# A change to a kernel

A Trainium2 kernel in raw Bass for eight cores. Each change is traced through the code before it is run; then its result is given, and at the end why.

## The inputs

From the reference program:

~~~python
kernel_name = 'mk_seq_postln_d1_jaxref_1024_7bf56a'
~~~

The reference program's inputs, by name, type and shape, before any split over the cores:

~~~text
L0_attn_h: float32 [8, 4096, 1024]
L0_attn_W_dkv: float32 [1024, 128]
L0_attn_b_dkv: float32 [128]
L0_attn_W_dq: float32 [1024, 128]
L0_attn_b_dq: float32 [128]
L0_attn_W_uk: float32 [128, 768]
L0_attn_b_uk: float32 [768]
L0_attn_W_uv: float32 [128, 1024]
L0_attn_b_uv: float32 [1024]
L0_attn_W_uq: float32 [128, 768]
L0_attn_b_uq: float32 [768]
L0_attn_W_qr: float32 [128, 256]
L0_attn_b_qr: float32 [256]
L0_attn_W_kr: float32 [1024, 256]
L0_attn_b_kr: float32 [256]
L0_attn_W_o: float32 [1024, 1024]
L0_attn_b_o: float32 [1024]
L0_ffn_kernel: float32 [1024, 1024]
L0_ffn_bias: float32 [1024]
L0_ffn_a: float32 [1024, 16]
L0_ffn_b: float32 [16, 1024]
~~~

## The kernel

This version passes the check below. Parts that the changes do not touch are left out, as marked.

~~~python
import numpy as np
import ml_dtypes
import concourse.bass as bass
import concourse.mybir as mybir
from concourse.bass_utils import run_bass_kernel_spmd
from contextlib import ExitStack
F32 = mybir.dt.float32
BF16 = mybir.dt.bfloat16
AF = mybir.ActivationFunctionType
ALU = mybir.AluOpType
AX = mybir.AxisListType
bfdt = ml_dtypes.bfloat16
D = 1024
H = 16
NP = H // 2
RANK = 16
MAGIC = 12582912.0
def _host_layout(inp, S):
# ... lines 19 to 54 left out
    cosT = np.zeros((128, S), f32)
    sinT = np.zeros((128, S), f32)
    for h in range(16):
        for j in range(8):
            r = 16 * j + h
            cosT[r] = cos4[:, j % 4]
            sinT[r] = (-sin4[:, j % 4]) if j < 4 else sin4[:, j % 4]
    bpad = np.zeros((128, 1024), f32)
    bpad[0:16] = np.asarray(inp["L0_ffn_b"], f32)
    return dict(
        Wq_cat=Wq_cat, bq_cat=bq_cat, Wk_cat=Wk_cat, bk_cat=bk_cat,
        Wqr_jm=Wqr_jm, bqr_jm=bqr_jm, Wkr_jm=Wkr_jm, bkr_jm=bkr_jm,
        cosT=cosT.astype(bfdt), sinT=sinT.astype(bfdt), bpad=bpad,
# ... lines 68 to 73 left out
        W_dkv=np.asarray(inp["L0_attn_W_dkv"], f32),
        W_dq=np.asarray(inp["L0_attn_W_dq"], f32),
        W_uv=np.asarray(inp["L0_attn_W_uv"], f32),
        W_o=np.asarray(inp["L0_attn_W_o"], f32),
        W_ffn=np.asarray(inp["L0_ffn_kernel"], f32),
        a_l=np.asarray(inp["L0_ffn_a"], f32),
# ... lines 80 to 87 stand in the diff
    "ld_x0", "ld_x1", "st_x0", "st_x1", "st_out0", "st_out1",
    "ld_xe0", "ld_xe1", "ld_xe2", "ld_xe3", "st_end",
    "init", "bias_in", "x1b_done", "bias_e",
    "mm_ckv", "mm_cq", "mm_kr", "mm_kn", "mm_v", "s_done", "pv_done", "mm_misc",
    "mm_oe", "tr_e", "mm_ze", "mm_fe",
    "ev_ckv", "ev_cq", "ev_kr", "ev_kn", "exp_done", "ln_rstd", "x1b_e", "x1t_e", "fin_e", "lnr_e",
    "rope_k", "ev_v", "rope_q", "ev_misc", "den_free", "rec_done", "nrm_done", "ln_dve",
    "wj_free", "wq1", "wqz", "wscl", "add_e", "bn_e", "mv_e", "x1_e", "z_e", "nb_e",
)
def build_program(S):
    NQT = S // 512
    NKC = S // 128
    NSP = S // 512
    NPAIR = NQT * NP
    NG = NPAIR * NKC
    TU = NP * NKC
    LAST = NQT - 1
    nc = bass.Bass("TRN2", target_bir_lowering=False)
    dr = {}
    def din(name, shape, dt=F32):
        dr[name] = nc.dram_tensor(name, list(shape), dt, kind="ExternalInput").ap()
    din("h", (S, D))
# ... lines 110 to 134 left out
    def scratch(name, shape, dt):
        return nc.dram_tensor(name, list(shape), dt, kind="Internal").ap()
    rotk_scr = scratch("rotk_scr", [256, S], BF16)
    rotq_scr = scratch("rotq_scr", [256, 1024], BF16)
    cq_scr = scratch("cq_scr", [128, S], BF16)
# ... lines 140 to 144 left out
    Ksb = sbt("Ksb", [128, NP * S], BF16)
    Vsb = sbt("Vsb", [128, NKC * 1024], BF16)
    Qsb = sbt("Qsb", [128, NP * 512], BF16)
# ... lines 148 to 152 left out
    wq_sb = sbt("wq_sb", [128, 1024], BF16)
    wqr_sb = sbt("wqr_sb", [128, 256], BF16)
    a_sb = sbt("a_sb", [128, 128], BF16)
    bpad_sb = sbt("bpad_sb", [128, 1024], BF16)
    bo_sb = sbt("bo_sb", [128, 1024], BF16)
    bf_sb = sbt("bf_sb", [128, 1024], BF16)
    ident_sb = sbt("ident_sb", [128, 128], BF16)
    ones_sb = sbt("ones_sb", [128, 32], BF16)
    cq_sb = sbt("cq_sb", [128, 512], BF16)
    cos_sb = sbt("cos_sb", [128, 512], BF16)
    sin_sb = sbt("sin_sb", [128, 512], BF16)
    qra = sbt("qra", [128, 512], BF16)
    qrs = sbt("qrs", [128, 512], BF16)
    qrc = sbt("qrc", [128, 512], BF16)
    rec = sbt("rec", [128, 256], F32)
    rbc = sbt("rbc", [128, 512], F32)
    zb_sb = sbt("zb_sb", [128, 128], BF16)
    bdkv_sb = sbt("bdkv_sb", [128, 1], F32)
    bdq_sb = sbt("bdq_sb", [128, 1], F32)
    bqc_sb = sbt("bqc_sb", [128, NP], F32)
    bkc_sb = sbt("bkc_sb", [128, NP], F32)
    bqr_sb = sbt("bqr_sb", [128, 2], F32)
    bkr_sb = sbt("bkr_sb", [128, 2], F32)
# ... lines 176 to 187 left out
    def bank(b):
        return PS[:, 512 * b:512 * (b + 1)]
# ... lines 190 to 203 left out
    hTb = (osb[:, 0:4096], osb[:, 4096:8192], wbuf[:, 0:4096], wbuf[:, 4096:8192])
    Xb = X.ap().bitcast(BF16)
    wdkv_sb, wdq_sb, wkr_sb = Xb[:, 0:1024], Xb[:, 1024:2048], Xb[:, 2048:4096]
    wk_sb, wuv_sb, buv_sb = Psb[:, 0:1024], Psb[:, 1024:2048], Psb[:, 2048:3072]
# ... lines 208 to 216 stand in the diff
    x1be = [Vsb[:, 1024 * i:1024 * (i + 1)] for i in range(4)]
# ... lines 218 to 223 stand in the diff
    for T in range(NQT):
        qt, nx = T - 1, T + 1
        tail, more = T > 0, nx < NQT
        seq = []
        if tail:
            seq.append((4, ("qp", T, 7)))
# ... lines 230 to 235 left out
        if more:
            for k in range(2):
                seq.append((106, ("qr", nx, k)))
            seq.append((112, ("qp", nx, 0)))
            seq.append((112, ("qp", nx, 1)))
        if tail:
            seq.append((114, ("tr", qt, 3)))
        if more:
            seq.append((112, ("qp", nx, 2)))
# ... lines 245 to 255 left out
        for lo, st in seq:
# ... lines 257 to 285 left out
    misc_no = {}
# ... lines 287 to 290 left out
    for p in range(NP):
        misc_no["qp", 0, p] = n_misc
        n_misc += 1
    for tm, _, st in events:
        g = int(tm) // 256 * TU + int((tm % 256) * TU / 256)
        bg_at.setdefault(min(g, NG - 1), []).append(st)
    for g in sorted(bg_at):
        for st in bg_at[g]:
            if st[0] in ("qr", "qp", "tr", "z") or (st[0], st[-1]) in (("o", 3), ("f", 4)):
                misc_no[st] = n_misc
                n_misc += 1
    def misc_of(st):
        last = {"o": 3, "f": 4}
        return misc_no[st[:4] + (last[st[0]],)] if st[0] in last else misc_no[st]
# ... lines 305 to 307 left out
    for P in range(NPAIR):
        for k, off in enumerate((1, 2, 3, 4, 5, 5, 5 + max(1, NKC // 4 - 1))):
            ep_at.setdefault(min((P + 1) * NKC + off, NG), []).append((P, k))
    with ExitStack() as ctx:
# ... lines 312 to 317 stand in the diff
        ld_wo = [sem["ld_wo%d" % c] for c in range(4)]
        ld_wf = [sem["ld_wf%d" % c] for c in range(4)]
# ... lines 320 to 324 left out
        def _(sp):
            for nm, dst in (("ident", ident_sb), ("bdkv", bdkv_sb), ("bdq", bdq_sb),
                            ("bq_cat", bqc_sb), ("bk_cat", bkc_sb),
# ... lines 328 to 349 stand in the diff
                                 ).then_inc(sem["ld_tabq"], 16)
                if st[0] == "rope":
                    sp.wait_ge(sem["ev_misc"], misc_no["qr", qt, 1] + 1)
                    sp.dma_start(out=rotq_scr[128:256, 512 * par:512 * (par + 1)],
                                 in_=qrc[:, :]).then_inc(sem["st_rqc"], 16)
                    sp.wait_ge(sem["rope_q"], 5 * qt + 5)
                    sp.dma_start(out=rotq_scr[0:128, 512 * par:512 * (par + 1)],
                                 in_=qra[:, :]).then_inc(sem["st_rqa"], 16)
                if st[0] == "qp":
                    p = st[2]
                    sp.wait_ge(sem["st_rqc"], 16 * (qt + 1))
                    sp.wait_ge(sem["st_rqa"], 16 * (qt + 1))
                    sp.wait_ge(sem["ev_misc"], misc_no[st] + 1)
                    for r0, hh in ((48, 2 * p), (112, 2 * p + 1)):
                        src = rotq_scr[:, 512 * par:512 * (par + 1)].rearrange(
                            "(b j s) c -> b j s c", b=2, j=8)[:, :, hh:hh + 1, :].rearrange(
# ... lines 366 to 399 stand in the diff
                    if P:
                        sp.wait_ge(sem["nrm_done"], P)
                    for hh in range(2):
                        for q in range(2):
                            for r in range(2):
                                sp.dma_start(
                                    out=rbc[64 * hh + 32 * r:64 * hh + 32 * (r + 1),
                                            256 * q:256 * (q + 1)],
                                    in_=rec[64 * hh + 32 * q:64 * hh + 32 * (q + 1), :]
                                ).then_inc(sem["ld_rec"], 16)
            def tail_step(st):
                if st[0] == "xl":
# ... lines 412 to 420 left out
                    if ph == 1:
                        src = dr["h"][512 * qt + 128 * sub:512 * qt + 128 * (sub + 1), :]
                    else:
                        sp.wait_ge(st_x[sub % 2], 16 * (2 * qt + sub // 2 + 1))
                        src = x1_scr[128 * sub:128 * (sub + 1), :]
                    sp.dma_start(out=Xt(n), in_=src).then_inc(ld_x[n % 2], 16)
# ... lines 427 to 436 left out
                if st[0] == "wl":
# ... lines 438 to 442 left out
                    else:
                        sp.wait_ge(sem["mm_kr"], 2 * NSP)
                        sp.wait_ge(sem["mm_cq"], NSP)
# ... lines 446 to 458 left out
            for g in range(NG + 1):
# ... lines 460 to 473 left out
                if g == xe_at:
                    sp.wait_ge(sem["s_done"], xe_at)
                    for i in range(4):
                        sp.dma_start(out=XE[i], in_=dr["h"][512 * LAST + 128 * i:
# ... lines 478 to 485 left out
            sp.wait_ge(st_out[0], 16 * 2 * LAST)
            sp.wait_ge(st_out[1], 16 * 2 * LAST)
# ... lines 488 to 517 stand in the diff
            gp.memset(eps_sb[:, :], 1e-5).then_inc(sem["init"], 1)
            gp.memset(zb_sb[:, :], 0.0).then_inc(sem["init"], 1)
            gp.memset(ones_sb[:, :], 1.0).then_inc(sem["init"], 1)
            for s in range(2, NSP):
                load_h(s)
            gp.dma_start(out=a_sb[:, :].rearrange("p (c n) -> p c n", n=RANK),
# ... lines 524 to 530 stand in the diff
                    in_=dr["W_o"][512 * half:512 * (half + 1), :].rearrange("(j p) k -> p j k", p=128)
                ).then_inc(sem["st_wo"], 16)
            gp.wait_ge(sem["rope_k"], 5 * NSP)
            gp.dma_start(out=bo_sb[:, :], in_=dr["b_o"].partition_broadcast(128)
                         ).then_inc(sem["ld_tail"], 16)
            gp.dma_start(out=bf_sb[:, :], in_=dr["b_ffn"].partition_broadcast(128)
                         ).then_inc(sem["ld_tail"], 16)
            def tail_step(st):
                if st[0] == "xl":
# ... lines 540 to 544 left out
                    gp.tensor_tensor(Xt(n), Xt(n), (bo_sb if ph == 1 else bf_sb)[:, :], op=ALU.add
                                     ).then_inc(sem["bias_in"], 1)
                if st[0] == "la":
# ... lines 548 to 551 left out
                    gp.tensor_tensor(vare[:, :], mv[:, 1:2], eps_sb[:, 0:1], op=ALU.add
# ... lines 553 to 556 left out
                if st[0] == "ap" and st[2] == 1:
# ... lines 558 to 562 left out
                    elif sub:
                        gp.wait_ge(sem["mm_misc"], misc_no["tr", qt, sub - 1] + 1)
                    else:
                        gp.wait_ge(sem["mm_misc"], misc_no["tr", qt - 1, 3] + 1)
                    gp.tensor_copy(x1b[:, :], Xt(n)).then_inc(sem["x1b_done"], 1)
                if st[0] == "wo":
                    qt, c = st[1:]
                    if qt < 0:
                        gp.wait_ge(sem["st_wo"], 32)
                        gp.wait_ge(sem["mm_cq"], NSP)
                    else:
                        gp.wait_ge(sem["mm_misc"], misc_no["f", qt, 3, 1, 4] + 1)
                    gp.dma_start(out=wbuf[:, 2048 * c:2048 * (c + 1)],
                                 in_=wo_p[:, 2048 * c:2048 * (c + 1)]).then_inc(ld_wo[c], 16)
                if st[0] == "wf":
                    qt, c = st[1:]
                    gp.wait_ge(sem["st_wf"], 128)
                    gp.wait_ge(sem["mm_misc"], misc_no["o", qt, 3, 1, 3] + 1)
# ... lines 581 to 586 left out
            gp.memset(Vsb[:, 4096:4608], 0.0).then_inc(sem["init"], 1)
            for i in range(4):
                gp.wait_ge(ld_xe[i], 16)
                gp.wait_ge(sem["ld_tail"], 64)
                gp.tensor_tensor(XE[i], XE[i], bo_sb[:, :], op=ALU.add).then_inc(sem["bias_e"], 1)
            for i in range(4):
                gp.wait_ge(sem["x1_e"], i + 1)
                gp.tensor_tensor(XE[i], XE[i], bf_sb[:, :], op=ALU.add).then_inc(sem["bias_e"], 1)
        @block.tensor
# ... lines 596 to 669 stand in the diff
                    sub, half, c2 = st[2:]
                    if c2 == 0:
                        pe.wait_ge(sem["ev_misc"], misc_of(st))
                    for c in (2 * c2, 2 * c2 + 1):
                        if sub == 0 and half == 0:
                            pe.wait_ge(sem["nrm_done"], NP * qt + c + 1)
                            if c % 2 == 0:
                                pe.wait_ge(ld_wo[c2], 16 * (qt + 1))
                        m = pe.matmul(bank(7), osb_tok(qt, sub, c),
# ... lines 679 to 682 left out
                if st[0] == "tr":
                    sub = st[2]
                    pe.wait_ge(sem["ev_misc"], misc_no[st])
# ... lines 686 to 690 left out
                if st[0] == "z":
                    sub = st[2]
                    pe.wait_ge(sem["ev_misc"], misc_no[st])
# ... lines 694 to 699 left out
                if st[0] == "f":
                    sub, half, c2 = st[2:]
                    if c2 == 0:
                        pe.wait_ge(sem["ev_misc"], misc_of(st))
                    if sub == 0 and half == 0 and c2 < 4:
                        pe.wait_ge(ld_wf[c2], 16 * (qt + 1))
                    for c in range(2 * c2, min(8, 2 * c2 + 2)):
                        pe.matmul(bank(7), osb_tok(qt, sub, c),
                                  wbuf[:, 1024 * c + 512 * half:1024 * c + 512 * (half + 1)],
                                  start=(c == 0), stop=False)
                    if c2 == 4:
                        pe.matmul(bank(7), zb_sb[:, :], bpad_sb[:, 512 * half:512 * (half + 1)],
                                  start=False, stop=True).then_inc(sem["mm_misc"], 1)
            def scores(g):
                qt, p, kc = g // TU, (g // NKC) % NP, g % NKC
                b0 = 1024 * (g % 2)
                if g == 0:
# ... lines 717 to 725 stand in the diff
                    pe.wait_ge(ld_qr[p], 32 * (qt + 1))
                for hh in range(2):
                    rows = slice(64 * hh, 64 * (hh + 1))
                    k0 = S * p + 128 * kc
                    m = pe.matmul(PS[:, b0 + 512 * hh:b0 + 512 * (hh + 1)],
                                  Ksb[rows, k0:k0 + 128], Qsb[rows, 512 * p:512 * (p + 1)],
                                  tile_position=(64 * hh, 0))
                m.then_inc(sem["s_done"], 1)
            def values(g):
# ... lines 735 to 740 stand in the diff
                    pe.wait_ge(sem["exp_done"], u + 1)
                    p0 = 1024 * (u % 4)
                    for j in range(4):
                        v0 = 1024 * (u % NKC) + 128 * p + 32 * j
                        pe.matmul(PS[32 * j:32 * (j + 1), b0:b0 + 512], Vsb[:, v0:v0 + 32],
# ... lines 746 to 769 left out
            pe.wait_ge(sem["ev_misc"], n_misc)
            for i in range(4):
                for half in range(2):
                    for c in range(8):
                        if i == 0 and half == 0:
                            pe.wait_ge(sem["nrm_done"], NP * LAST + c + 1)
# ... lines 776 to 795 left out
            def ffn(i):
                if i == 0:
                    pe.wait_ge(sem["ld_wfk"], 64)
                for half in range(2):
                    if half:
                        pe.wait_ge(sem["z_e"], i + 1)
                    for c in range(8):
                        pe.matmul(bank(2 * i + half), osb_tok(LAST, i, c),
# ... lines 804 to 807 left out
                    pe.matmul(bank(2 * i + half), zbe[i], bpad_sb[:, 512 * half:512 * (half + 1)],
                              start=False, stop=True).then_inc(sem["mm_fe"], 1)
            for i in range(5):
                if i < 4:
                    turn(i)
                    lora(i)
                if i >= 1:
# ... lines 815 to 852 stand in the diff
            cell = [wjs[:, 32 * i:32 * (i + 1)] for i in range(4)]
            def inv_std(i, ph):
# ... lines 855 to 857 left out
                act.activation(cell[i][:, c0 + 14:c0 + 15], cell[i][:, c0 + 13:c0 + 14], AF.Ln,
                               bias=eps_sb[:, 0:1]).then_inc(sem["lnr_e"], 1)
# ... lines 860 to 862 left out
            for i in range(5):
                if i < 4:
                    inv_std(i, 0)
                    act.wait_ge(sem["nb_e"], i + 1)
                    act.activation(x1be[i], XE[i], AF.Identity, bias=cell[i][:, 14:15],
# ... lines 868 to 874 left out
            for i in range(4):
                inv_std(i, 1)
                act.wait_ge(sem["nb_e"], 4 + i + 1)
                for hf in range(2):
                    act.activation(XE[i][:, 512 * hf:512 * (hf + 1)],
                                   XE[i][:, 512 * hf:512 * (hf + 1)], AF.Identity,
                                   bias=cell[i][:, 30:31], scale=cell[i][:, 31:32]
# ... lines 882 to 893 stand in the diff
                qt = st[1]
                if st[0] == "qr":
                    blk = st[2]
                    dve.wait_ge(sem["mm_misc"], misc_no[st] + 1)
                    if qt:
# ... lines 899 to 940 stand in the diff
                    dve.wait_ge(sem["pv_done"], (P + 1) * NKC)
                    if P:
                        dve.wait_ge(sem["ld_rec"], 128 * P)
                    dve.tensor_copy(rec[:, :], PS[:, 3072:3328]).then_inc(sem["den_free"], 1)
                if 1 <= k <= 4:
# ... lines 946 to 948 left out
                    dve.reciprocal(rec[:, cols], rec[:, cols]).then_inc(sem["rec_done"], 1)
                if k == 6:
                    dve.wait_ge(sem["ld_rec"], 128 * (P + 1))
                    if qt >= 2 and p == 0:
                        dve.wait_ge(sem["mm_misc"], misc_no["f", qt - 2, 3, 1, 4] + 1)
                    dve.tensor_tensor(osb_pair(qt, p), bank(4 + P % 2), rbc[:, :], op=ALU.mult
# ... lines 955 to 961 left out
            def tail_step(st):
                if (st[0], st[-1]) in (("o", 3), ("f", 4)):
# ... lines 964 to 968 left out
                    dve.tensor_tensor(Xh(n, half), bank(7), Xh(n, half), op=ALU.add
                                      ).then_inc(sem["ev_misc"], 1)
                    dve.wait_ge(sem["ev_misc"], m + 1)
# ... lines 972 to 977 left out
                if st[0] == "tr":
                    qt, sub = st[1:]
                    dve.wait_ge(sem["mm_misc"], misc_no[st] + 1)
                    dve.tensor_copy(osb_sub(qt, sub),
                                    PSb[:, 7168:8192].rearrange("p (c t) -> p c t", t=128)
                                    ).then_inc(sem["ev_misc"], 1)
                if st[0] == "z":
                    qt, sub = st[1:]
                    dve.wait_ge(sem["mm_misc"], misc_no[st] + 1)
                    if qt == 0 and sub == 0:
                        dve.wait_ge(sem["init"], 4)
                    dve.tensor_copy(zb_sb[0:16, :], PS[0:16, 3584:3712]).then_inc(sem["ev_misc"], 1)
                if st[0] == "wj":
# ... lines 991 to 999 left out
                    if j >= 8:
                        dve.wait_ge(sem["wscl"], 4)
                        dve.tensor_scalar(Xt(j), Xt(j), scl[:, 2:3], MAGIC, op0=ALU.mult,
# ... lines 1003 to 1010 stand in the diff
                                          op1=ALU.mult).then_inc(sem["wqz"], 1)
                if st[0] == "ws":
# ... lines 1013 to 1020 left out
            for g in range(NG + 1):
                for P, k in ep_at.get(g, ()):
                    ep_step(P, k)
                for st in bg_at.get(g, ()):
                    if st[0] in ("qr", "qp", "rope"):
                        q_step(st)
# ... lines 1027 to 1083 left out
def kernel(**inputs):
    h_all = np.asarray(inputs["L0_attn_h"], np.float32)
    B, S, _ = h_all.shape
# ... lines 1087 to 1098 left out
~~~

## The check

Each version is built for the chip and then run in the instruction-level simulator with its race detector on. The run must end, and the outputs must be finite and agree with the reference within bounds. A version can fail by a data race, a semaphore race, a deadlock, NaN or inf, wrong values, a read of memory that it has not written, or a refusal by the build. The simulator fills memory that was never written with NaN and refuses most reads of bytes that still belong to an earlier tile.

## Change 1, to the kernel above

~~~diff
--- before.py
+++ after.py
@@ -80,8 +80,9 @@
     )
 SEMS = (
     "ld_small", "ld_buv", "ld_wdkv", "ld_wdq", "ld_wkr", "ld_wk", "ld_wuv", "ld_wq", "ld_tail",
-    "ld_ht0", "ld_ht1", "ld_ht2", "ld_ht3", "ld_tabk", "ld_tabq", "st_cq0", "st_cq1", "st_rk",
-    "ld_krot", "ld_cq", "st_rqa", "st_rqc",
+    "ld_ht0", "ld_ht1", "ld_ht2", "ld_ht3", "ld_tabk0", "ld_tabk1", "ld_h0", "ld_tabq", "st_cq0", "st_cq1",
+    "st_rk0", "st_rk1",
+    "ld_krot0", "ld_krot1", "ld_cq", "st_rqa", "st_rqc",
     "ld_qr0", "ld_qr1", "ld_qr2", "ld_qr3", "ld_qr4", "ld_qr5", "ld_qr6", "ld_qr7",
     "ld_rec", "st_wo", "st_wf", "ld_wj0", "ld_wj1", "st_max", "ld_max",
     "ld_wo0", "ld_wo1", "ld_wo2", "ld_wo3", "ld_wf0", "ld_wf1", "ld_wf2", "ld_wf3", "ld_wfk",
@@ -208,9 +209,16 @@
     ckv_sb = (Psb[:, 3072:3584], Psb[:, 3584:4096])
     cqst = (x1b[:, 0:512], x1b[:, 512:1024])
     rbcb = rbc.ap().bitcast(BF16)
-    kra, krs = rbcb[:, 0:512], rbcb[:, 512:1024]
-    krc = rec.ap().bitcast(BF16)
-    kcos, ksin = bo_sb[:, 0:512], bf_sb[:, 0:512]
+    krs = rbcb[:, 512:1024]
+    v_last = 1024 * (NKC - 4)
+    kra = (Vsb[:, v_last:v_last + 512], rbcb[:, 0:512])
+    krc = (Vsb[:, v_last + 512:v_last + 1024], rec.ap().bitcast(BF16))
+    kcos = (bo_sb[:, 0:512], bo_sb[:, 512:1024])
+    ksin = (bf_sb[:, 0:512], bf_sb[:, 512:1024])
+    def ht_total(s):
+        return 32 * (s // 4 + 1) - (16 if s % 4 == 0 else 0)
+    def cq_stores(s):
+        return s // 2 if s % 2 == 0 else s // 2 + 1
     KsbF = Ksb.ap().bitcast(F32)
     wfk = Ksb[:, 0:8192]
     XE = [KsbF[:, 4096 + 1024 * i:4096 + 1024 * (i + 1)] for i in range(4)]
@@ -218,6 +226,8 @@
     zbe = [Vsb[:, 4096 + 128 * i:4096 + 128 * (i + 1)] for i in range(4)]
     wfk_at = LAST * TU + NKC * 8192 // S
     xe_at = LAST * TU + NKC * 16384 // S
+    q0_at = [(s, k) for s in range(1, NSP + 1) for k in ((0, 2) if NSP > 4 else (0, 2, 4))][:10]
+    q0_steps = [("qr", 0, 0), ("qr", 0, 1)] + [("qp", 0, p) for p in range(NP)]
     events = []
     def at(tile, t, st):
         events.append((tile * 256 + t, len(events), st))
@@ -312,6 +322,9 @@
         sem = {n: ctx.enter_context(nc.semaphore(n)) for n in SEMS}
         block = ctx.enter_context(nc.Block())
         ld_ht = [sem["ld_ht%d" % b] for b in range(4)]
+        st_rk = (sem["st_rk0"], sem["st_rk1"])
+        ld_krot = (sem["ld_krot0"], sem["ld_krot1"])
+        ld_tabk = (sem["ld_tabk0"], sem["ld_tabk1"])
         st_cq = (sem["st_cq0"], sem["st_cq1"])
         ld_qr = [sem["ld_qr%d" % p] for p in range(8)]
         ld_wj = (sem["ld_wj0"], sem["ld_wj1"])
@@ -328,22 +341,20 @@
                             ("bqr_jm", bqr_sb), ("bkr_jm", bkr_sb)):
                 sp.dma_start(out=dst[:, :], in_=dr[nm]).then_inc(sem["ld_small"], 16)
             def tables_k(s):
-                if s:
-                    sp.wait_ge(sem["rope_k"], 5 * s)
-                sp.dma_start(out=kcos, in_=dr["cosT"][:, 512 * s:512 * (s + 1)]
-                             ).then_inc(sem["ld_tabk"], 16)
-                sp.dma_start(out=ksin, in_=dr["sinT"][:, 512 * s:512 * (s + 1)]
-                             ).then_inc(sem["ld_tabk"], 16)
+                sp.dma_start(out=kcos[s % 2], in_=dr["cosT"][:, 512 * s:512 * (s + 1)]
+                             ).then_inc(ld_tabk[s % 2], 16)
+                sp.dma_start(out=ksin[s % 2], in_=dr["sinT"][:, 512 * s:512 * (s + 1)]
+                             ).then_inc(ld_tabk[s % 2], 16)
             def q_step(st):
                 qt, par = st[1], st[1] % 2
                 tau = 512 * qt
                 if st[0] == "ql":
-                    sp.wait_ge(st_cq[par], 16 * (qt // 2 + 1))
                     if qt:
+                        sp.wait_ge(st_cq[par], 16 * cq_stores(qt))
                         sp.wait_ge(sem["mm_misc"], misc_no["qp", qt - 1, 7] + 1)
                         sp.wait_ge(sem["rope_q"], 5 * qt)
-                    sp.dma_start(out=cq_sb[:, :], in_=cq_scr[:, tau:tau + 512]
-                                 ).then_inc(sem["ld_cq"], 16)
+                        sp.dma_start(out=cq_sb[:, :], in_=cq_scr[:, tau:tau + 512]
+                                     ).then_inc(sem["ld_cq"], 16)
                     sp.dma_start(out=cos_sb[:, :], in_=dr["cosT"][:, tau:tau + 512]
                                  ).then_inc(sem["ld_tabq"], 16)
                     sp.dma_start(out=sin_sb[:, :], in_=dr["sinT"][:, tau:tau + 512]
@@ -366,34 +377,47 @@
                             "b j s c -> (b j s) c")
                         sp.dma_start(out=Qsb[r0:r0 + 16, 512 * p:512 * (p + 1)], in_=src
                                      ).then_inc(ld_qr[p], 16)
-            Q0 = [("ql", 0), ("rope", 0)] + [("qp", 0, p) for p in range(NP)]
-            tables_k(0)
-            for s in range(NSP):
+            def rot_load(s):
                 tau = 512 * s
-                sp.wait_ge(sem["ev_kr"], 2 * s + 2)
-                sp.dma_start(out=rotk_scr[128:256, tau:tau + 512], in_=krc
-                             ).then_inc(sem["st_rk"], 16)
-                sp.wait_ge(sem["ev_cq"], s + 1)
-                sp.dma_start(out=cq_scr[:, tau:tau + 512], in_=cqst[s % 2]
-                             ).then_inc(st_cq[s % 2], 16)
-                sp.wait_ge(sem["rope_k"], 5 * s + 5)
-                sp.dma_start(out=rotk_scr[0:128, tau:tau + 512], in_=kra
-                             ).then_inc(sem["st_rk"], 16)
-                if s + 1 < NSP:
-                    tables_k(s + 1)
-                if s == 1:
-                    q_step(Q0[0])
-                sp.wait_ge(sem["st_rk"], 32 * (s + 1))
+                if s >= 2:
+                    sp.wait_ge(ld_krot[s % 2], 32 * (s // 2))
+                sp.wait_ge(st_rk[s % 2], 32 * (s // 2 + 1))
                 sp.wait_ge(sem["ev_kn"], 8 * (s + 1))
                 for r0, odd in ((48, 0), (112, 1)):
                     src = rotk_scr[:, tau:tau + 512].rearrange(
                         "(bj p two) c -> bj p two c", p=NP, two=2)[:, :, odd, :]
                     dst = Ksb[r0:r0 + 16, 0:NP * S].rearrange("r (p c) -> r p c", c=S)[
                         :, :, tau:tau + 512]
-                    sp.dma_start(out=dst, in_=src).then_inc(sem["ld_krot"], 16)
+                    sp.dma_start(out=dst, in_=src).then_inc(ld_krot[s % 2], 16)
+            tables_k(0)
+            tables_k(1)
+            for s in range(NSP):
+                tau = 512 * s
+                sp.wait_ge(sem["ev_kr"], 2 * s + 2)
+                sp.dma_start(out=rotk_scr[128:256, tau:tau + 512], in_=krc[s % 2]
+                             ).then_inc(st_rk[s % 2], 16)
+                sp.wait_ge(sem["rope_k"], 5 * s + 5)
+                sp.dma_start(out=rotk_scr[0:128, tau:tau + 512], in_=kra[s % 2]
+                             ).then_inc(st_rk[s % 2], 16)
+                if s + 2 < NSP:
+                    tables_k(s + 2)
+                if s:
+                    sp.wait_ge(sem["ev_cq"], s + 1)
+                    sp.dma_start(out=cq_scr[:, tau:tau + 512], in_=cqst[s % 2]
+                                 ).then_inc(st_cq[s % 2], 16)
+                    rot_load(s - 1)
+                if s == 0:
+                    q_step(("ql", 0))
                 if s == 2:
-                    for st in Q0[1:]:
-                        q_step(st)
+                    q_step(("rope", 0))
+                if s >= 3:
+                    for p in range(NP):
+                        if q0_at[2 + p][0] == s - 1 or (s == 3 and q0_at[2 + p][0] < s - 1):
+                            q_step(("qp", 0, p))
+            rot_load(NSP - 1)
+            for p in range(NP):
+                if q0_at[2 + p][0] >= NSP - 1:
+                    q_step(("qp", 0, p))
             def ep_step(P, k):
                 if k == 5:
                     sp.wait_ge(sem["rec_done"], 4 * (P + 1))
@@ -488,30 +512,31 @@
             sp.wait_ge(sem["st_end"], 16 * 8)
         @block.gpsimd
         def _(gp):
-            gp.dma_start(out=wdkv_sb, in_=dr["W_dkv"].rearrange("(c p) n -> p c n", p=128)
-                         ).then_inc(sem["ld_wdkv"], 16)
             def load_h(s):
                 b = s % 4
                 if s >= 4:
                     gp.wait_ge(sem["mm_cq"], s - 3)
                 if s >= 2:
-                    gp.wait_ge(ld_ht[(s - 2) % 4], 32 * ((s - 2) // 4 + 1))
+                    gp.wait_ge(ld_ht[(s - 2) % 4], ht_total(s - 2))
                 for k in range(2):
                     gp.dma_start(
                         out=hTb[b][:, 2048 * k:2048 * (k + 1)].rearrange("p (c t) -> p c t", t=512),
                         in_=dr["hT"][512 * k:512 * (k + 1), 512 * s:512 * (s + 1)].rearrange(
-                            "(c p) t -> p c t", p=128)).then_inc(ld_ht[b], 16)
+                            "(c p) t -> p c t", p=128)
+                    ).then_inc(sem["ld_h0"] if s == 0 and k == 0 else ld_ht[b], 16)
+            gp.dma_start(out=wdkv_sb, in_=dr["W_dkv"].rearrange("(c p) n -> p c n", p=128)
+                         ).then_inc(sem["ld_wdkv"], 16)
             load_h(0)
             gp.dma_start(out=wkr_sb.rearrange("p (c k) -> p c k", k=256),
                          in_=dr["Wkr_jm"].rearrange("(c p) k -> p c k", p=128)
                          ).then_inc(sem["ld_wkr"], 16)
             gp.dma_start(out=wdq_sb, in_=dr["W_dq"].rearrange("(c p) n -> p c n", p=128)
                          ).then_inc(sem["ld_wdq"], 16)
+            load_h(1)
             gp.dma_start(out=wk_sb, in_=dr["Wk_cat"]).then_inc(sem["ld_wk"], 16)
             gp.dma_start(out=wuv_sb, in_=dr["W_uv"]).then_inc(sem["ld_wuv"], 16)
             gp.dma_start(out=buv_sb, in_=dr["b_uv"].partition_broadcast(128)
                          ).then_inc(sem["ld_buv"], 16)
-            load_h(1)
             gp.dma_start(out=wq_sb[:, :], in_=dr["Wq_cat"]).then_inc(sem["ld_wq"], 16)
             gp.dma_start(out=wqr_sb[:, :], in_=dr["Wqr_jm"]).then_inc(sem["ld_wq"], 16)
             gp.memset(half_sb[:, :], -0.5).then_inc(sem["init"], 1)
@@ -524,7 +549,8 @@
                          in_=dr["a_l"].rearrange("(c p) n -> p c n", p=128)
                          ).then_inc(sem["ld_tail"], 16)
             gp.dma_start(out=bpad_sb[:, :], in_=dr["bpad"]).then_inc(sem["ld_tail"], 16)
-            gp.wait_ge(sem["ld_krot"], 32 * NSP)
+            for par in range(2):
+                gp.wait_ge(ld_krot[par], 16 * NSP)
             for half in range(2):
                 gp.dma_start(
                     out=wo_p[:, 4096 * half:4096 * (half + 1)].rearrange("p (j k) -> p j k", k=1024),
@@ -596,74 +622,90 @@
         def _(pe):
             def q_step(st):
                 qt = st[1]
-                n = misc_no[st] if st[0] != "rope" else 0
+                n = misc_no[st]
+                out = bank(7) if qt else bank(1)
                 if st[0] == "qr":
                     blk = st[2]
                     if blk == 0:
-                        pe.wait_ge(sem["ld_cq"], 16 * (qt + 1))
-                        if qt == 0:
+                        if qt:
+                            pe.wait_ge(sem["ld_cq"], 16 * qt)
+                        else:
                             pe.wait_ge(sem["ld_wq"], 32)
-                            pe.wait_ge(sem["ev_v"], 24)
                     if n:
                         pe.wait_ge(sem["ev_misc"], n)
-                    pe.matmul(bank(7), wqr_sb[:, 128 * blk:128 * (blk + 1)], cq_sb[:, :]
+                    pe.matmul(out, wqr_sb[:, 128 * blk:128 * (blk + 1)], cq_sb[:, :]
                               ).then_inc(sem["mm_misc"], 1)
                 if st[0] == "qp":
                     p = st[2]
                     pe.wait_ge(sem["ev_misc"], n)
-                    pe.matmul(bank(7), wq_sb[:, 128 * p:128 * (p + 1)], cq_sb[:, :]
+                    pe.matmul(out, wq_sb[:, 128 * p:128 * (p + 1)], cq_sb[:, :]
                               ).then_inc(sem["mm_misc"], 1)
-            for s in range(NSP):
+            def ckv_mm(s):
                 hT = hTb[s % 4]
-                ckv = ckv_sb[s % 2]
-                pe.wait_ge(ld_ht[s % 4], 32 * (s // 4 + 1))
                 if s == 0:
                     pe.wait_ge(sem["ld_wdkv"], 16)
+                    pe.wait_ge(sem["ld_h0"], 16)
                 else:
                     pe.wait_ge(sem["ev_ckv"], s)
+                    pe.wait_ge(ld_ht[s % 4], ht_total(s))
                 for c in range(8):
+                    if s == 0 and c == 4:
+                        pe.wait_ge(ld_ht[0], ht_total(0))
                     m = pe.matmul(bank(0), wdkv_sb[:, 128 * c:128 * (c + 1)],
                                   hT[:, 512 * c:512 * (c + 1)], start=(c == 0), stop=(c == 7))
                 m.then_inc(sem["mm_ckv"], 1)
-                if s == 0:
-                    pe.wait_ge(sem["ld_wkr"], 16)
+            def kr_cq_mm(s, n):
+                hT, c = hTb[s % 4], n % 8
+                if n < 16:
+                    blk = n // 8
+                    if n == 0 and s == 0:
+                        pe.wait_ge(sem["ld_wkr"], 16)
+                    if c == 0 and s:
+                        pe.wait_ge(sem["ev_kr"], 2 * s - 1 + blk)
+                    m = pe.matmul(bank(2 + blk),
+                                  wkr_sb[:, 256 * c + 128 * blk:256 * c + 128 * (blk + 1)],
+                                  hT[:, 512 * c:512 * (c + 1)], start=(c == 0), stop=(c == 7))
+                    if c == 7:
+                        m.then_inc(sem["mm_kr"], 1)
                 else:
-                    pe.wait_ge(sem["ev_kr"], 2 * s)
-                for blk in range(2):
-                    for c in range(8):
-                        m = pe.matmul(bank(2 + blk),
-                                      wkr_sb[:, 256 * c + 128 * blk:256 * c + 128 * (blk + 1)],
-                                      hT[:, 512 * c:512 * (c + 1)], start=(c == 0), stop=(c == 7))
-                    m.then_inc(sem["mm_kr"], 1)
-                if s == 0:
-                    pe.wait_ge(sem["ld_wdq"], 16)
-                else:
-                    pe.wait_ge(sem["ev_cq"], s)
-                for c in range(8):
+                    if n == 16 and s == 0:
+                        pe.wait_ge(sem["ld_wdq"], 16)
+                    if n == 16 and s:
+                        pe.wait_ge(sem["ev_cq"], s)
+                        done = sum(1 for a, _ in q0_at if a <= s)
+                        pe.wait_ge(sem["ev_misc"], done)
                     m = pe.matmul(bank(1), wdq_sb[:, 128 * c:128 * (c + 1)],
                                   hT[:, 512 * c:512 * (c + 1)], start=(c == 0), stop=(c == 7))
-                m.then_inc(sem["mm_cq"], 1)
-                pe.wait_ge(sem["ev_ckv"], s + 1)
-                if s == 0:
+                    if c == 7:
+                        m.then_inc(sem["mm_cq"], 1)
+            def kv_mm(s, k):
+                ckv = ckv_sb[s % 2]
+                if k == 0:
+                    pe.wait_ge(sem["ev_ckv"], s + 1)
+                if s == 0 and k == 0:
                     pe.wait_ge(sem["ld_wk"], 16)
                     pe.wait_ge(sem["ld_wuv"], 16)
-                if s == 3:
-                    pe.wait_ge(sem["ev_misc"], 10)
+                if 8 * s + k >= 2:
+                    pe.wait_ge(sem["ev_kn"], 8 * s + k - 1)
+                pe.matmul(bank(4 + k % 2), wk_sb[:, 128 * k:128 * (k + 1)], ckv
+                          ).then_inc(sem["mm_kn"], 1)
+                i, half = k // 2, k % 2
+                if 8 * s + k >= 2:
+                    pe.wait_ge(sem["ev_v"], 8 * s + k - 1)
+                pe.matmul(bank(6 + half), ckv[:, 128 * i:128 * (i + 1)],
+                          wuv_sb[:, 512 * half:512 * (half + 1)]).then_inc(sem["mm_v"], 1)
+            for s in range(NSP + 1):
+                if s < NSP:
+                    ckv_mm(s)
                 for k in range(8):
-                    if 8 * s + k >= 2:
-                        pe.wait_ge(sem["ev_kn"], 8 * s + k - 1)
-                    pe.matmul(bank(4 + k % 2), wk_sb[:, 128 * k:128 * (k + 1)], ckv
-                              ).then_inc(sem["mm_kn"], 1)
-                    i, half = k // 2, k % 2
-                    if 8 * s + k >= 2:
-                        pe.wait_ge(sem["ev_v"], 8 * s + k - 1)
-                    pe.matmul(bank(6 + half), ckv[:, 128 * i:128 * (i + 1)],
-                              wuv_sb[:, 512 * half:512 * (half + 1)]).then_inc(sem["mm_v"], 1)
-                if s == 2:
-                    q_step(("qr", 0, 0))
-                    q_step(("qr", 0, 1))
-                    for p in range(NP):
-                        q_step(("qp", 0, p))
+                    if s:
+                        kv_mm(s - 1, k)
+                    if (s, k) in q0_at:
+                        pe.wait_ge(sem["ev_cq"], s)
+                        q_step(q0_steps[q0_at.index((s, k))])
+                    if s < NSP:
+                        for n in range(3 * k, 3 * k + 3):
+                            kr_cq_mm(s, n)
             def tail_step(st):
                 qt = st[1]
                 if st[0] == "o":
@@ -717,9 +759,10 @@
                     pe.wait_ge(sem["ev_ckv"], NSP)
                     pe.wait_ge(sem["ev_cq"], NSP)
                     pe.wait_ge(sem["ev_kr"], 2 * NSP)
-                    pe.wait_ge(sem["ev_kn"], 8 * NSP)
-                    pe.wait_ge(sem["ev_v"], 8 * NSP)
-                    pe.wait_ge(sem["ld_krot"], 32 * NSP)
+                    pe.wait_ge(sem["ev_misc"], 10)
+                if g < NKC and kc % 4 == 0:
+                    pe.wait_ge(sem["ev_kn"], 8 * (kc // 4 + 1))
+                    pe.wait_ge(ld_krot[kc // 4 % 2], 32 * (kc // 8 + 1))
                 if g >= 2:
                     pe.wait_ge(sem["exp_done"], g - 1)
                 if kc == 0:
@@ -735,6 +778,9 @@
                 P, p = g // NKC, (g // NKC) % NP
                 b0 = 2048 + 512 * (P % 2)
                 first, last = g % NKC == 0, g % NKC == NKC - 2
+                if g == 0:
+                    pe.wait_ge(sem["ev_kn"], 8 * NSP)
+                    pe.wait_ge(sem["ev_v"], 8 * NSP)
                 if first and P >= 2:
                     pe.wait_ge(sem["nrm_done"], P - 1)
                 for u in (g, g + 1):
@@ -815,38 +861,45 @@
                     ffn(i - 1)
         @block.scalar
         def _(act):
-            for s in range(NSP):
-                tau = 512 * s
-                act.wait_ge(sem["mm_ckv"], s + 1)
+            def kr_evac(s, blk):
+                if s >= 2:
+                    act.wait_ge(st_rk[s % 2], 32 * (s // 2))
+                act.wait_ge(sem["mm_kr"], 2 * s + blk + 1)
+                act.activation((krc if blk else kra)[s % 2], bank(2 + blk), AF.Identity,
+                               bias=bkr_sb[:, blk:blk + 1]).then_inc(sem["ev_kr"], 1)
+            for s in range(NSP + 1):
                 if s == 0:
                     act.wait_ge(sem["ld_small"], 16 * 7)
-                if s >= 2:
-                    act.wait_ge(sem["mm_v"], 8 * (s - 1))
-                act.activation(ckv_sb[s % 2], bank(0), AF.Identity, bias=bdkv_sb[:, 0:1]
-                               ).then_inc(sem["ev_ckv"], 1)
-                if s:
-                    act.wait_ge(sem["st_rk"], 32 * s)
-                act.wait_ge(sem["mm_kr"], 2 * s + 1)
-                act.activation(kra, bank(2), AF.Identity, bias=bkr_sb[:, 0:1]
-                               ).then_inc(sem["ev_kr"], 1)
-                act.wait_ge(sem["mm_kr"], 2 * s + 2)
-                act.activation(krc, bank(3), AF.Identity, bias=bkr_sb[:, 1:2]
-                               ).then_inc(sem["ev_kr"], 1)
-                act.wait_ge(sem["mm_cq"], s + 1)
-                if s >= 2:
-                    act.wait_ge(st_cq[s % 2], 16 * (s // 2))
-                act.activation(cqst[s % 2], bank(1), AF.Identity, bias=bdq_sb[:, 0:1]
-                               ).then_inc(sem["ev_cq"], 1)
-                for p in range(NP):
-                    act.wait_ge(sem["mm_kn"], 8 * s + p + 1)
-                    act.activation(Ksb[:, S * p + tau:S * p + tau + 512], bank(4 + p % 2),
-                                   AF.Identity, bias=bkc_sb[:, p:p + 1]).then_inc(sem["ev_kn"], 1)
+                if s < NSP:
+                    act.wait_ge(sem["mm_ckv"], s + 1)
+                    if s >= 2:
+                        act.wait_ge(sem["mm_v"], 8 * (s - 1))
+                    act.activation(ckv_sb[s % 2], bank(0), AF.Identity, bias=bdkv_sb[:, 0:1]
+                                   ).then_inc(sem["ev_ckv"], 1)
+                for k in range(8):
+                    if s:
+                        t0 = S * k + 512 * (s - 1)
+                        act.wait_ge(sem["mm_kn"], 8 * (s - 1) + k + 1)
+                        act.activation(Ksb[:, t0:t0 + 512], bank(4 + k % 2), AF.Identity,
+                                       bias=bkc_sb[:, k:k + 1]).then_inc(sem["ev_kn"], 1)
+                    if s < NSP and k == 2:
+                        kr_evac(s, 0)
+                    if s < NSP and k == 5:
+                        kr_evac(s, 1)
+                if s < NSP:
+                    act.wait_ge(sem["mm_cq"], s + 1)
+                    if s >= 3:
+                        act.wait_ge(st_cq[s % 2], 16 * cq_stores(s - 2))
+                    act.activation(cqst[s % 2] if s else cq_sb[:, :], bank(1), AF.Identity,
+                                   bias=bdq_sb[:, 0:1]).then_inc(sem["ev_cq"], 1)
             for g in range(NG):
                 act.wait_ge(sem["s_done"], g + 1)
                 if g >= 4:
                     act.wait_ge(sem["pv_done"], g - 3)
                 if g == 0:
                     act.wait_ge(sem["init"], 4)
+                if g == 2:
+                    act.wait_ge(sem["ev_v"], 8 * NSP)
                 act.activation(Psb[:, 1024 * (g % 4):1024 * (g % 4 + 1)],
                                PS[:, 1024 * (g % 2):1024 * (g % 2 + 1)],
                                AF.Exp, scale=0.125).then_inc(sem["exp_done"], 1)
@@ -882,12 +935,14 @@
                                    ).then_inc(sem["fin_e"], 1)
         @block.vector
         def _(dve):
-            def rotate(a, sw, cos, sin, name, n0):
+            def rot_swap(a, sw, name):
                 dve.tensor_copy(sw[0:64, :], a[64:128, :]).then_inc(sem[name], 1)
                 dve.tensor_copy(sw[64:128, :], a[0:64, :]).then_inc(sem[name], 1)
+            def rot_mult(a, sw, cos, sin, name, n0):
                 dve.wait_ge(sem[name], n0 + 2)
                 dve.tensor_tensor(a, a, cos, op=ALU.mult).then_inc(sem[name], 1)
                 dve.tensor_tensor(sw, sw, sin, op=ALU.mult).then_inc(sem[name], 1)
+            def rot_add(a, sw, name, n0):
                 dve.wait_ge(sem[name], n0 + 4)
                 dve.tensor_tensor(a, a, sw, op=ALU.add).then_inc(sem[name], 1)
             def q_step(st):
@@ -899,42 +954,53 @@
                         dve.wait_ge(sem["st_rqc" if blk else "st_rqa"], 16 * qt)
                     if qt == 0 and blk == 0:
                         dve.wait_ge(sem["ld_small"], 16 * 7)
-                    dve.tensor_scalar((qrc if blk else qra)[:, :], bank(7), bqr_sb[:, blk:blk + 1],
+                    dve.tensor_scalar((qrc if blk else qra)[:, :], bank(7 if qt else 1), bqr_sb[:, blk:blk + 1],
                                       None, op0=ALU.add).then_inc(sem["ev_misc"], 1)
                 if st[0] == "rope":
                     dve.wait_ge(sem["ld_tabq"], 32 * (qt + 1))
                     dve.wait_ge(sem["ev_misc"], misc_no["qr", qt, 0] + 1)
                     if qt:
                         dve.wait_ge(sem["rope_q"], 5 * qt)
-                    rotate(qra[:, :], qrs[:, :], cos_sb[:, :], sin_sb[:, :], "rope_q", 5 * qt)
+                    rot_swap(qra[:, :], qrs[:, :], "rope_q")
+                    rot_mult(qra[:, :], qrs[:, :], cos_sb[:, :], sin_sb[:, :], "rope_q", 5 * qt)
+                    rot_add(qra[:, :], qrs[:, :], "rope_q", 5 * qt)
                 if st[0] == "qp":
                     p = st[2]
                     dve.wait_ge(sem["mm_misc"], misc_no[st] + 1)
                     if qt:
                         dve.wait_ge(sem["s_done"], ((qt - 1) * NP + p + 1) * NKC)
-                    dve.tensor_scalar(Qsb[:, 512 * p:512 * (p + 1)], bank(7), bqc_sb[:, p:p + 1],
+                    dve.tensor_scalar(Qsb[:, 512 * p:512 * (p + 1)], bank(7 if qt else 1), bqc_sb[:, p:p + 1],
                                       None, op0=ALU.add).then_inc(sem["ev_misc"], 1)
-            for s in range(NSP):
-                dve.wait_ge(sem["ev_kr"], 2 * s + 1)
-                dve.wait_ge(sem["ld_tabk"], 32 * (s + 1))
-                if s:
-                    dve.wait_ge(sem["rope_k"], 5 * s)
-                rotate(kra, krs, kcos, ksin, "rope_k", 5 * s)
-                if s == 0:
+            def v_evac(s, k):
+                i, half = k // 2, k % 2
+                if s == 0 and k == 0:
                     dve.wait_ge(sem["ld_buv"], 16)
+                if s == NSP - 1 and k == 0:
+                    dve.wait_ge(st_rk[0], 32 * (NSP // 2))
+                dve.wait_ge(sem["mm_v"], 8 * s + k + 1)
+                v0 = 1024 * (4 * s + i) + 512 * half
+                dve.tensor_tensor(Vsb[:, v0:v0 + 512], bank(6 + half),
+                                  buv_sb[:, 512 * half:512 * (half + 1)], op=ALU.add
+                                  ).then_inc(sem["ev_v"], 1)
+            for s in range(NSP + 1):
+                a, n0 = kra[s % 2], 5 * s
                 for k in range(8):
-                    i, half = k // 2, k % 2
-                    dve.wait_ge(sem["mm_v"], 8 * s + k + 1)
-                    v0 = 1024 * (4 * s + i) + 512 * half
-                    dve.tensor_tensor(Vsb[:, v0:v0 + 512], bank(6 + half),
-                                      buv_sb[:, 512 * half:512 * (half + 1)], op=ALU.add
-                                      ).then_inc(sem["ev_v"], 1)
-                if s == 2:
-                    q_step(("qr", 0, 0))
-                    q_step(("qr", 0, 1))
-                    q_step(("rope", 0))
-                    for p in range(NP):
-                        q_step(("qp", 0, p))
+                    if s:
+                        v_evac(s - 1, k)
+                    if (s, k) in q0_at:
+                        q_step(q0_steps[q0_at.index((s, k))])
+                    if s < NSP and k == 3:
+                        dve.wait_ge(sem["ev_kr"], 2 * s + 1)
+                        if s:
+                            dve.wait_ge(sem["rope_k"], n0)
+                        rot_swap(a, krs, "rope_k")
+                    if s < NSP and k == 4:
+                        dve.wait_ge(ld_tabk[s % 2], 32 * (s // 2 + 1))
+                        rot_mult(a, krs, kcos[s % 2], ksin[s % 2], "rope_k", n0)
+                    if s < NSP and k == 5:
+                        rot_add(a, krs, "rope_k", n0)
+                    if s == 1 and k == 7:
+                        q_step(("rope", 0))
             def ep_step(P, k):
                 qt, p = P // NP, P % NP
                 if k == 0:
@@ -1003,8 +1069,8 @@
                                           op1=ALU.add).then_inc(sem["wq1"], 1)
                         dve.wait_ge(sem["wq1"], j - 7)
                         if j == 8:
-                            dve.wait_ge(st_cq[0], 16 * ((NSP + 1) // 2))
-                            dve.wait_ge(st_cq[1], 16 * (NSP // 2))
+                            dve.wait_ge(st_cq[0], 16 * cq_stores(NSP - 2))
+                            dve.wait_ge(st_cq[1], 16 * cq_stores(NSP - 1))
                         else:
                             dve.wait_ge(sem["st_wf"], 16 * (j - 8))
                         dve.tensor_scalar(x1b[:, :], Xt(j), MAGIC, scl[:, 1:2], op0=ALU.subtract,
~~~

### Trace

1. Hunks in order.
- SEMS: `ld_tabk`, `st_rk` and `ld_krot` split by parity; `ld_h0` added, a net of four more.
- Buffers: `kra`, `krc`, `kcos`, `ksin` become pairs. `kra[0]`/`krc[0]` lie in Vsb at `v_last`, `kra[1]` in rbc, `krc[1]` in rec. Helpers `ht_total`, `cq_stores`.
- `q0_at`, `q0_steps`: a schedule for the first Q tile.
- SP: tables two ahead, `rot_load` one step late, `cq_scr` not stored for s=0, new Q0 placement.
- GpSimd: `load_h(1)` earlier, first half on `ld_h0`, parity waits on `ld_krot`.
- PE: kv matmuls of s-1 interleaved with kr/cq of s; Q0 in bank 1 instead of 7; split waits in `scores` and `values`.
- ACT: interleaved evacuations; s=0 cq goes into cq_sb; `ev_v` wait at exp g=2.
- DVE: rotation in three parts, interleaved V evacuation, new `st_cq` totals.

2. Size. XE reaches bf16 column 16384 of Ksb, which has 8·S columns, so S≥2048 and NSP≥4. NSP=4 and NSP=8 are traced.
For NSP=4, `q0_at` is (1,0),(1,2),(1,4),(2,0)…(3,4),(4,0). For NSP=8 it is (1,0),(1,2)…(5,0),(5,2). Each has ten entries, in the order qr0, qr1, qp0..7.

3. Can bank 1 be shared by cq and Q0 without a collision?
cq starts at n=16, which is in k=5 (n=15,16,17); Q0 uses k≤4, so no cq group is open when Q0 writes. Q0 at step s waits `pe.wait_ge(sem["ev_cq"], s)`, the ACT read of cq s-1. Consecutive Q0 matmuls wait `ev_misc` ≥ n, the DVE read.
Before n=16, `done = sum(1 for a, _ in q0_at if a <= s)` is waited on `ev_misc`: NSP=4 gives 3, 6, 9. The last Q0 at (4,0) is covered by `pe.wait_ge(sem["ev_misc"], 10)` before scores(0) takes banks 0 and 1. The zero region is per bank, so matmuls interleaved into banks 4 to 7 leave the bank 2/3 groups alone.

4. Who writes cq_sb before qr0? ACT writes it at s=0 with `cqst[s % 2] if s else cq_sb[:, :]`, then `ev_cq` becomes 1, and PE at (1,0) waits 1. The reload for qt=1 waits `mm_misc` for qp7. Its `ld_cq` target is 16·qt=16, the first load.
`cq_stores` gives 1→1, 2→1, 3→2, 4→2, matching a missing s=0 store. ACT's s=3 reuse of `cqst[1]` waits 16, s=4 waits 16 on parity 0. The `wj` waits use NSP-2→1 and NSP-1→2 for NSP=4: both are the full totals.

5. Does `kra[0]`/`krc[0]` in Vsb meet V data?
For NSP=4, `v_last`=12288, which v_evac(3, k=0) and k=1 overwrite. The last even use is s=2. `dve.wait_ge(st_rk[0], 32 * (NSP // 2))` wants 64: s=0 and s=2, two DMAs each. So both stores have landed before k=0; k=1 follows on DVE. ACT's and DVE's own writes precede those stores through `ev_kr` and `rope_k`. Closed.
For odd s, rec is rewritten by DVE after `pv_done` ≥ NKC. That lies behind scores at kc=NKC-4, which waits `ld_krot[1]` ≥ 64, which lies behind `rot_load(3)` and its `st_rk[1]` ≥ 64. rbc is rewritten by SP after the same `rot_load` wait.

6. DMA semaphores shared by two transfers: can a wait be met by a mixture?
`st_rk`: waits are 32·(s//2) on ACT and 32·(s//2+1) in `rot_load`. SP issues store s only after ACT passed the wait for s-2, so increments cannot mix.
`ld_krot`: `rot_load(s)` first waits for s-2. `ld_tabk`: tables s+2 go out after `rope_k` 5s+5, itself after DVE's wait for tables s.
`ld_ht[0]`: s=0 adds 16, s=4 adds 32, target 48; the s=4 load follows `mm_cq`≥1. At s=0, chunks 0..3 are the first half under `ld_h0`, and c==4 waits 16. kr and cq follow in PE order.

7. Rotation on DVE, s=0: swap at k=3 waits `ev_kr`≥1; mult at k=4 waits rope_k≥2 and tables 32; add at k=5 waits 4. s=1 swap waits rope_k≥5 before overwriting krs. Self-dependencies therefore have semaphore waits. The bo_sb/bf_sb halves are replaced by `b_o` and `b_ffn` only after rope_k reaches 5·NSP.

8. Can the interleave deadlock? Middle trip s=2. PE k=2: kv(1,2) wants `ev_kn`≥9 and `ev_v`≥9, both from k=0; then Q0; then n=6,7,8. n=8 wants `ev_kr`≥4, the previous trip.
ACT k=2 evacuates kn 2, then wants `mm_kr`≥5 from n=7: issued. It also wants st_rk[0]≥32, a store that SP made at s=0 after rope_k 5. DVE k=3 wants ev_kr≥5, which ACT supplies. PE k=6 wants `ev_v` through k=4, after that swap: available. ACT's k=5 evacuation wants n=15, which PE reaches before n=16.
SP s=2: ev_kr 6, rope_k 15, ev_cq 3, then rot_load(1) wants ev_kn 16, made in trip 2. No edge runs back.

9. SP placement of Q0. NSP=4: at s=3, entries with step ≤2 are p=0..3; after the loop, steps ≥3 are p=4..7. NSP=8: s=3..6 covers p=0..7, none repeated afterwards. DVE's rope at (1,7) follows qr0 at (1,0); SP's rope waits rope_q 5 and ev_misc 2.

10. Attention start. scores at kc multiple of 4 waits `ev_kn` 8(s+1) and `ld_krot[s%2]` 32(s//2+1); for kc=12 that is 32 and 64, exact.
values(0) waits `ev_kn` and `ev_v` totals before banks 4 to 6; bank 7 Q tiles come later in PE order.
Exp writes Psb over wk (g=0), wuv (g=1), buv (g=2), ckv (g=3). The first two and the last are PE reads issued before scores; the PSUM page states that matmuls complete in program order, so s_done orders them. buv is read by DVE, hence `if g == 2: act.wait_ge(sem["ev_v"], 8 * NSP)`.

11. ckv reuse: ACT s waits mm_v 8(s-1), all of kv(s-2). hT reuse: mm_cq is posted by the final hT reader of a step. GpSimd's ld_krot waits are 16·NSP each: 64 for NSP=4, matching two loads of 32.

12. New operands: bf16 SBUF outputs from PSUM on ACT and DVE, legal; semaphores stay near a hundred, of the 256 on the core, of which some are reserved. `n = misc_no[st]` on PE drops the rope guard; the PE background loop is left out, so whether rope reaches it is not visible, and the direct calls pass only qr and qp.

13. Weighing: no fault was found. The riskiest new access is the staging of K rotation in Vsb, closed by `dve.wait_ge(st_rk[0], 32 * (NSP // 2))`; next is bank 1, closed by the `ev_misc` wait on `done`. A pass is forecast, with residual doubt from unseen lines.

Verdict before the run: it passes the check (chance of passing: 86 in 100).

### Result

The version passed the check. It also gave the right result on a Trainium2 chip.

## Why change 1 passed

A near version failed with a semaphore race:

~~~text
SemaphoreRace: PE (I-3029) waits for semaphore $121 ld_krot >= 192, which can be met by SP (I-167) (incremented it to 176), SP (I-168) (incremented it to 192) and also by SP (I-167) (incremented it to 176), SP (I-168) (incremented it to 192), SP (I-192) (incremented it to 256): on hardware the wait may pass after either.
~~~

From that version to this one:

~~~diff
--- before.py
+++ after.py
@@ -83,5 +83,5 @@
     "ld_ht0", "ld_ht1", "ld_ht2", "ld_ht3", "ld_tabk0", "ld_tabk1", "ld_h0", "ld_tabq", "st_cq0", "st_cq1",
     "st_rk0", "st_rk1",
-    "ld_krot", "ld_cq", "st_rqa", "st_rqc",
+    "ld_krot0", "ld_krot1", "ld_cq", "st_rqa", "st_rqc",
     "ld_qr0", "ld_qr1", "ld_qr2", "ld_qr3", "ld_qr4", "ld_qr5", "ld_qr6", "ld_qr7",
     "ld_rec", "st_wo", "st_wf", "ld_wj0", "ld_wj1", "st_max", "ld_max",
@@ -324,4 +324,5 @@
         ld_ht = [sem["ld_ht%d" % b] for b in range(4)]
         st_rk = (sem["st_rk0"], sem["st_rk1"])
+        ld_krot = (sem["ld_krot0"], sem["ld_krot1"])
         ld_tabk = (sem["ld_tabk0"], sem["ld_tabk1"])
         st_cq = (sem["st_cq0"], sem["st_cq1"])
@@ -379,4 +380,6 @@
             def rot_load(s):
                 tau = 512 * s
+                if s >= 2:
+                    sp.wait_ge(ld_krot[s % 2], 32 * (s // 2))
                 sp.wait_ge(st_rk[s % 2], 32 * (s // 2 + 1))
                 sp.wait_ge(sem["ev_kn"], 8 * (s + 1))
@@ -386,5 +389,5 @@
                     dst = Ksb[r0:r0 + 16, 0:NP * S].rearrange("r (p c) -> r p c", c=S)[
                         :, :, tau:tau + 512]
-                    sp.dma_start(out=dst, in_=src).then_inc(sem["ld_krot"], 16)
+                    sp.dma_start(out=dst, in_=src).then_inc(ld_krot[s % 2], 16)
             tables_k(0)
             tables_k(1)
@@ -547,5 +550,6 @@
                          ).then_inc(sem["ld_tail"], 16)
             gp.dma_start(out=bpad_sb[:, :], in_=dr["bpad"]).then_inc(sem["ld_tail"], 16)
-            gp.wait_ge(sem["ld_krot"], 32 * NSP)
+            for par in range(2):
+                gp.wait_ge(ld_krot[par], 16 * NSP)
             for half in range(2):
                 gp.dma_start(
@@ -759,5 +763,5 @@
                 if g < NKC and kc % 4 == 0:
                     pe.wait_ge(sem["ev_kn"], 8 * (kc // 4 + 1))
-                    pe.wait_ge(sem["ld_krot"], 32 * (kc // 4 + 1))
+                    pe.wait_ge(ld_krot[kc // 4 % 2], 32 * (kc // 8 + 1))
                 if g >= 2:
                     pe.wait_ge(sem["exp_done"], g - 1)
~~~

Splitting the single K-rotation total into waits per chunk is the part that the near version got wrong. Before the change PE waited once, `pe.wait_ge(sem["ld_krot"], 32 * NSP)`. That is the full total, so no later transfer could help meet it. Now `scores` waits, for `g < NKC`, slice by slice at each `kc % 4 == 0`, and all but the last counts on a semaphore are partial.

The near version made that partial wait on one semaphore. Its message names the wait at 192 = 32·6 (kc = 20), met by I-167 and I-168 (176, 192) or with I-192 (256) also counted. Only `rot_load` adds to `ld_krot`, 32 counts a slice in SP order, so 176 and 192 are the two transfers of `rot_load(5)` and 256 is the second transfer of `rot_load(7)`. Nothing waited for slice 5 before the loads of `rot_load(6)` were issued. The Trainium skill's DMA page gives the rule: two DMAs in flight on one semaphore can fill each other's count, since engines finish independently. A wait could then pass with rows of `Ksb` still stale; no chip run of that version is shown.

Here slices alternate between `ld_krot[s % 2]`, and `sp.wait_ge(ld_krot[s % 2], 32 * (s // 2))` holds `rot_load(s)` until slice s-2 has landed. PE's `32 * (kc // 8 + 1)` for slice 5 is 96 on `ld_krot[1]`; slice 7 cannot be issued before that count is reached.

The trace in hindsight. The forecast was right. Step 6 decided it: "`ld_krot`: `rot_load(s)` first waits for s-2" is, together with the split by parity, the protection that the near version lacks. It asked whether increments of two transfers could mix, the question behind the message. The recount agrees on the `q0_at` lists, the `done` values 3, 6, 9, the `cq_stores` totals, the 48 on `ld_ht[0]`, and the 32 and 64 at kc = 12. The message's 256 shows the near run had at least eight slices, which fits the NSP=8 case; the trace lists that case's schedule in steps 2 and 9, while most of its other counts are for NSP=4. Step 12 rested on the left-out PE background loop for `misc_no[st]`; the pass settles that for this run.

To carry over. When one wait for the full total of a DMA semaphore is broken into partial waits, check for each that no later transfer on that semaphore can be issued before the count is reached.
